# A change to a kernel

A Trainium2 kernel in raw Bass. Each change is traced through the code before it is run; then its result is given, and at the end why.

## The inputs

From the reference program:

~~~python
kernel_name = 'mk_seq_postln_d1_jaxref_r4_1cc643'
_drawn_inputs = setup_inputs
def setup_inputs(seed: int=0):
    np.random.seed(seed)
    _w = jnp.asarray
    def _L0_attn_setup():
        import jax, jax.numpy as jnp
        import numpy as np
        B, T, C = (4, 512, 256)
        H = 16
        D = C // H
        key = jax.random.key(seed)
        k1, k2, k3, k4, k5 = jax.random.split(key, 5)
        s = 0.02
        return {'x': jax.random.normal(k1, (B, T, C), dtype=jnp.float32), 'Wqkv': jax.random.normal(k2, (C, 3 * C), dtype=jnp.float32) * s, 'bqkv': jnp.zeros((3 * C,), dtype=jnp.float32), 'Wout': jax.random.normal(k3, (C, C), dtype=jnp.float32) * s, 'bout': jnp.zeros((C,), dtype=jnp.float32)}
    _L0_attn_in = _L0_attn_setup()
    def _L0_ffn_setup():
        import jax, jax.numpy as jnp
        import numpy as np
        D_IN, D_HID = (256, 1024)
        def _ternary(key, shape):
            return jax.random.randint(key, shape, -1, 2).astype(jnp.float32)
        def _tlin(x, w, s):
            return jnp.einsum('bsi,oi->bso', x, w) * s
        key = jax.random.key(seed)
        ks = jax.random.split(key, 12)
        inv = lambda fan: 1.0 / np.sqrt(fan).astype(np.float32)
        return {'x': jax.random.normal(ks[0], (4, 512, D_IN), dtype=jnp.float32), 'w1_w': _ternary(ks[1], (D_HID, D_IN)), 'w1_s': jax.random.uniform(ks[2], (D_HID,), dtype=jnp.float32) * inv(D_IN), 'w2_w': _ternary(ks[3], (D_HID, D_IN)), 'w2_s': jax.random.uniform(ks[4], (D_HID,), dtype=jnp.float32) * inv(D_IN), 'h1_w': _ternary(ks[5], (D_HID, D_HID)), 'h1_s': jax.random.uniform(ks[6], (D_HID,), dtype=jnp.float32) * inv(D_HID), 'h2_w': _ternary(ks[7], (D_HID, D_HID)), 'h2_s': jax.random.uniform(ks[8], (D_HID,), dtype=jnp.float32) * inv(D_HID), 'w3_w': _ternary(ks[9], (D_IN, D_HID)), 'w3_s': jax.random.uniform(ks[10], (D_IN,), dtype=jnp.float32) * inv(D_HID)}
    _L0_ffn_in = _L0_ffn_setup()
    _d = {'L0_attn_x': _L0_attn_in['x'], 'L0_attn_Wqkv': _L0_attn_in['Wqkv'], 'L0_attn_bqkv': _L0_attn_in['bqkv'], 'L0_attn_Wout': _L0_attn_in['Wout'], 'L0_attn_bout': _L0_attn_in['bout'], 'L0_ffn_w1_w': _L0_ffn_in['w1_w'], 'L0_ffn_w1_s': _L0_ffn_in['w1_s'], 'L0_ffn_w2_w': _L0_ffn_in['w2_w'], 'L0_ffn_w2_s': _L0_ffn_in['w2_s'], 'L0_ffn_h1_w': _L0_ffn_in['h1_w'], 'L0_ffn_h1_s': _L0_ffn_in['h1_s'], 'L0_ffn_h2_w': _L0_ffn_in['h2_w'], 'L0_ffn_h2_s': _L0_ffn_in['h2_s'], 'L0_ffn_w3_w': _L0_ffn_in['w3_w'], 'L0_ffn_w3_s': _L0_ffn_in['w3_s']}
    _x0 = _d['L0_attn_x']
    _d['L0_attn_x'] = jax.random.normal(jax.random.fold_in(jax.random.key(seed), 1), (16, 512, 256), dtype=_x0.dtype)
    del _x0
    return _d
def setup_inputs(seed=0):
    import zlib
    import numpy as np
    out = dict(_drawn_inputs(seed))
    spreads = {'L0_attn_bqkv': (0.0, 0.1), 'L0_attn_bout': (0.0, 0.1)}
    factors = {'L0_attn_Wqkv': 4.786,
     'L0_ffn_w1_w': 8.0,
     'L0_ffn_w1_s': 8.0,
     'L0_ffn_w2_w': 8.0,
     'L0_ffn_w2_s': 8.0,
     'L0_ffn_h1_w': 8.0,
     'L0_ffn_h1_s': 8.0,
     'L0_ffn_h2_w': 8.0,
     'L0_ffn_h2_s': 8.0,
     'L0_ffn_w3_w': 8.0,
     'L0_ffn_w3_s': 8.0}
    for name, (base, spread) in spreads.items():
        noise = np.random.default_rng([zlib.crc32(name.encode()), seed]).standard_normal(out[name].shape)
        drawn = base * np.exp(spread * noise) if base else spread * noise
        out[name] = jnp.asarray(drawn.astype(out[name].dtype))
    for name, factor in factors.items():
        out[name] = (out[name] * factor).astype(out[name].dtype)
    return out
~~~

## The kernel

This version passes the check below. Parts that the changes do not touch are left out, as marked.

~~~python
from contextlib import ExitStack
import numpy as np
import concourse.bass as bass
from concourse import mybir
F32 = mybir.dt.float32
F32R = mybir.dt.float32r
BF16 = mybir.dt.bfloat16
I32 = mybir.dt.int32
ACT = mybir.ActivationFunctionType
ALU = mybir.AluOpType
AX_X = mybir.AxisListType.X
P = 128
B, T, C = 16, 512, 256
H = 16
D = C // H
HID = 1024
SCALE = float(D) ** -0.5
EPS = 1e-5
NEG = -3.0e38
PIECE = 2048
LOW_BITS = 0xFFF
CB = C // P
KB = HID // P
TB = T // P
HALF = T // 2
G = 4
NG = H // G
PAIRS = G // 2
PARTS = 3
SROWS = 4 * D
NM_ROWS = 2 * G
VW = D + 1
EXP_UNITS = [0, 4, 8, 10, 11]
MISC = 3
ORDER = """
# ... lines 36 to 79 left out
HEAD_ORDER = """
# ... lines 81 to 104 left out
FIRST_ORDER = """
max:0:1:3:0 exp:0:0:0 exp:0:0:1 table:0:Exp:0 max:0:1:3:1 exp:0:0:2 table:0:Gelu:1 y:-1:0:0 exp:0:0:3
exp:0:0:4 exp:0:0:5 exp:0:0:6 exp:0:0:7 pv:0:0:0 exp:0:0:8 max:0:1:3:2 max:0:1:3:3 exp:0:0:9 max:0:1:2:0
exp:0:0:10 max:0:1:2:1 pv:0:0:1 max:0:1:2:2 max:0:1:2:3 y:-1:0:1 y:-1:1:0 max:0:1:1:0 pv:0:0:2 pv:0:0:3
max:0:1:1:1 o_out:0:0 stack:0:2 y:-1:1:1 max:0:1:1:2 max:0:1:1:3 max:0:1:0:0 max:0:1:0:1 max:0:1:0:2
max:0:1:0:3 neg_split:0:1 ln1_stats:-1 neg_max:0:1 table:0:Exp:2 qk:0:3 load_xT:1 ln1:-1 exp:0:1:0 exp:0:1:1
max:0:2:3:0 exp:0:1:2 max:0:2:3:1 exp:0:1:3 max:0:2:3:2 x1_turn:-1:0 max:0:2:3:3 exp:0:1:4 x1_turn:-1:1
exp:0:1:5 pv:0:1:0 exp:0:1:6 exp:0:1:7 weight_flag:0
"""
def plan(order):
    def value(word):
        return int(word) if word.lstrip("-").isdigit() else word
    steps = [[value(w) for w in entry.split(":")] for entry in order.split()]
    return [(s[0], s[1], tuple(s[2:])) for s in steps]
STEPS = plan(ORDER)
HEAD = plan(HEAD_ORDER)
FIRST = plan(FIRST_ORDER)
PARTED = {"h1": 2, "h2": 2, "ffn_out": 1, "y": 1}
def bank_of(kind, off, args):
    return (kind, off, args[:PARTED[kind]]) if kind in PARTED else (kind, off, args)
def ring_banks(plan_steps):
    at, banks = 0, {}
    for kind, off, args in plan_steps:
        if kind == "den_turn":
            keys = [(kind, off, (m,)) for m in range(CB)]
        elif kind in ("qk", "v", "gu", "x1_turn", "neg_max", "bias", "weight_flag") or kind in PARTED:
            keys = [bank_of(kind, off, args)]
        else:
            keys = []
        for key in keys:
            if key not in banks:
                banks[key] = at % MISC
                at += 1
    return banks
BANKS = ring_banks(STEPS)
BANKS["weight_flag", 0, ()] = BANKS["gu", -1, (0, 0)]
HEAD_BANKS = ring_banks(HEAD)
def qk_before(half):
    first = next(n for n, s in enumerate(STEPS) if s[0] == "gu" and s[2][0] == half)
    return sum(s[0] == "qk" for s in STEPS[:first]) - sum(s[0] == "qk" and s[1] == 0 for s in STEPS)
def gated_before(g):
    at = next(n for n, s in enumerate(STEPS) if s[0] == "qk" and s[2] == (g,))
    return sum(s[0] == "ffn_hi" for s in STEPS[:at])
def steps_of(i):
    if i == 0:
        return HEAD
    steps = [s for s in STEPS if i is None or 0 <= i + s[1] < B]
    return FIRST + [s for s in steps if s not in FIRST] if i == 1 else steps
def banks_of(steps):
    return HEAD_BANKS if steps is HEAD else BANKS
def over(nc, base, name, shape, dt):
    return nc.alloc_sbuf_tensor_at(name, shape, dt, offset=base)
def build(nc, x, xT, w_qk, w_v, w_out, w_ffn, cols_in, b_out, s3, out):
    with ExitStack() as ctx:
        def sb(name, shape, dt=F32):
            return ctx.enter_context(nc.sbuf_tensor(name, shape, dt))
        def psum(name, shape):
            return ctx.enter_context(nc.psum_tensor(name, shape, F32))
        def sem(name):
            return ctx.enter_context(nc.semaphore(name))
        def dram(name, shape):
            return nc.dram_tensor(name, shape, F32, kind="Internal").ap()
        W1 = sb("W1", [P, CB, HID], F32R)
        W2 = sb("W2", [P, CB, HID], F32R)
        H1 = sb("H1", [P, KB, HID], F32R)
        H2 = sb("H2", [P, KB, HID], F32R)
        W3 = sb("W3", [P, KB, C], F32R)
        FFN = (W1, W2, H1, H2, W3)
        Wqk = sb("Wqk", [P, CB, NG, P])
        Wv = sb("Wv", [P, CB, C])
        Wout = sb("Wout", [P, CB, C])
        Qs = sb("Qs", [P, 2, PAIRS, 2, T], F32R)
        Ks = sb("Ks", [P, 2, PAIRS, T], F32R)
        Vo = sb("Vo", [P, TB, H, VW])
        o_at = nc.sbuf_base
        Osb = sb("Osb", [P, T])
        th = over(nc, o_at, "th", [P, 2, HALF], F32)
        rec = over(nc, o_at, "rec", [4 * H, T], F32R)
        dn = over(nc, o_at, "dn", [P, H * T // P], F32)
        rc = over(nc, o_at + 4 * H * T // P, "rc", [P, 2, H * T // P], F32R)
        Oc = sb("Oc", [P, CB, T])
        low_at = nc.sbuf_base
        Xhi = sb("Xhi", [P, KB, HALF], F32R)
        low = over(nc, low_at, "low_bits", [P, PIECE], I32)
        xlo_at = nc.sbuf_base
        Xlo = sb("Xlo", [P, KB, HALF], F32R)
        y_at = nc.sbuf_base
        Yhi = sb("Yhi", [P, KB, HALF], F32R)
        Ylo = sb("Ylo", [P, KB, HALF], F32R)
        x1_at = nc.sbuf_base
        x1Thi = sb("x1Thi", [P, CB, T], F32R)
        x1Tlo = sb("x1Tlo", [P, CB, T], F32R)
        full_h = sb("full_h", [P, HALF])
        Kx = over(nc, xlo_at, "Kx", [P, 2, PAIRS, T], F32R)
        Qx = over(nc, y_at, "Qx", [P, 2, PAIRS, 2, T], F32R)
        cx = over(nc, x1_at, "cx", [P, 2, 2, T], F32R)
        xz = sb("xz", [P, 2, TB, C])
        probs_a = sb("probs_a", [P, PAIRS, 2, T])
        probs_b = sb("probs_b", [P, PAIRS, 2, T - P])
        c_at = nc.sbuf_base
        c_own = sb("c", [P, 2, T], F32R)
        full_g = over(nc, c_at, "full_g", [P, 2, HALF], F32)
        xTs = sb("xTs", [P, CB, T])
        n_at = nc.sbuf_base
        nm = sb("nm", [NM_ROWS, T], F32R)
        sel = over(nc, n_at, "sel", [4 * H, CB, P], F32R)
        mask = sb("mask", [P, T], BF16)
        ident = sb("ident", [P, P], F32R)
# ... lines 213 to 216 left out
        s1_c, s2_c, sh1_c, sh2_c = (cols[:, 8 * n:8 * n + 8] for n in (1, 2, 3, 4))
# ... lines 218 to 236 left out
        PIECES = [(n, k) for n, w in enumerate(FFN) for k in range(0, w.shape[1], PIECE // w.shape[2])]
# ... lines 238 to 246 left out
        f_ready, y_ready, r_ready = map(sem, ("f_ready", "y_ready", "r_ready"))
        qk_hi, exp_done, tanh_done, x_hi, h_full = map(sem, ("qk_hi", "exp_done", "tanh_done", "x_hi", "h_full"))
        o_out, nm_done, x1_hi, v_copied = map(sem, ("o_out", "nm_done", "x1_hi", "v_copied"))
        qk_lo, m_done, m_split, gated, ffn_full, h_lo = map(sem, ("qk_lo", "m_done", "m_split", "gated", "ffn_full", "h_lo"))
        x1_lo, rc_done, o_norm, ln1, ln2 = map(sem, ("x1_lo", "rc_done", "o_norm", "ln1", "ln2"))
        mask_done, x_lo, xr_ready, ln1_pow, ln2_pow = map(sem, ("mask_done", "x_lo", "xr_ready", "ln1_pow", "ln2_pow"))
# ... lines 253 to 256 left out
        TABLES = sum(kind == "table" for kind, _, _ in STEPS)
        HEAD_TABLES = sum(kind == "table" for kind, _, _ in HEAD)
        SAVES = 16 * 4
        N_CONSTS = 10
        def need(eng, s, n):
            if not (isinstance(n, int) and n <= 0):
                eng.wait_ge(s, n)
        def held(eng):
            eng.sem_inc(passed, 1)
        def pipeline(eng, body):
            for i in (0, 1, 2):
                body(i, steps_of(i), i % 2)
            with nc.Fori(3, B - 2, 2, engines=bass.OrderedEngineSet([eng.engine]), hint_back_edge=True) as i:
                for n in range(2):
                    body(i + n, steps_of(None), (3 + n) % 2)
            for i in (B - 1, B, B + 1):
                body(i, steps_of(i), i % 2)
        def stacks(steps, off, g):
            if steps is HEAD and off == 0 and g >= 2:
                return Qx[:, g - 2], Kx[:, g - 2]
            return Qs[:, g % 2], Ks[:, g % 2]
        def stack_landed(steps, off, b, g):
            if steps is HEAD and off == 0:
                return stack_in[g], 64
            return stack_in[g % 2], (b * 2 + g // 2) * 64
        def saving(steps, off, b, g):
            if steps is HEAD and off == 0:
                return head_saved[g], SAVES
            return qk_saved, ((b - 1) * NG + g + 1) * SAVES
        def halves(steps, off, g):
            return cx[:, g - 1] if steps is HEAD and off == 0 and g in (1, 2) else c_own
        def e_of(g, kt, p):
            return (g * TB + kt) * PAIRS + p
        def unit_of(g, kt, p):
            last = EXP_UNITS[kt] + (2 * p + 1 if kt < 2 else p if kt == 2 else 0)
            return g * EXP_UNITS[-1] + last
        def heads_of(u):
            kt = next(k for k in range(TB) if u < EXP_UNITS[k + 1])
            n = u - EXP_UNITS[kt]
            return kt, ([(n // 2, n % 2)] if kt < 2 else [(n, s) for s in range(2)] if kt == 2 else
                        [(p, s) for p in range(PAIRS) for s in range(2)])
        def pairs_done(u):
            kt, heads = heads_of(u)
            return kt, [p for p, s in heads if s == 1]
        def probs_of(kt, p):
            return (probs_b if kt % 2 else probs_a)[:, p]
        HEADS = NG * TB * G
        UNITS = NG * EXP_UNITS[-1]
        def u_of(kind, half, j):
            return (2 * half + (kind == "h2")) * KB + j
        def e_cols(kt):
            return T - kt * P
        def m_cols(t):
            return (t + 1) * P
        def piece(p):
            n, k = PIECES[p]
            blocks = PIECE // FFN[n].shape[2]
            return n, slice(k, k + blocks), slice(k * P, (k + blocks) * P)
        def save_halves(queue, c, g, saved):
            q_rows, k_rows = slice(0, G * D), slice(G * D, P)
            queue.dma_start(qk_d[g, q_rows, 0], c[q_rows, 0]).then_inc(saved, 16)
            queue.dma_start(qk_d[g, q_rows, 1:3], c[q_rows]).then_inc(saved, 16)
            queue.dma_start(qk_d[g, k_rows, 0:2], c[k_rows]).then_inc(saved, 16)
            queue.dma_start(qk_d[g, k_rows, 2], c[k_rows, 0]).then_inc(saved, 16)
        block = ctx.enter_context(nc.Block())
        @block.sync
        def _(sp):
# ... lines 324 to 330 left out
            def move(i, steps, odd):
                for kind, off, a in steps:
# ... lines 333 to 347 left out
                    elif kind == "stack":
                        g, = a
                        Q, K = stacks(steps, off, g)
# ... lines 351 to 365 left out
                    elif kind == "neg_max":
                        g, = a
                        Q, _ = stacks(steps, off, g)
# ... lines 369 to 404 left out
        def _(pool):
# ... lines 406 to 409 left out
            pool.wait_ge(consts, 2)
            nc.gpsimd.memset(probs_a[2 * H:4 * H, 0, 0, 0:C], 0.0).then_inc(consts, 1)
            pool.wait_ge(consts, 3)
            nc.gpsimd.memset(minus_half, -0.5).then_inc(consts, 1)
            nc.gpsimd.memset(ones_c, 1.0).then_inc(consts, 1)
            nc.gpsimd.memset(Vo[:], 1.0).then_inc(consts, 1)
            pool.wait_ge(consts, 6)
            nc.gpsimd.affine_select(out=eye, in_=eye, compare_op=ALU.not_equal, fill=1.0, base=0,
# ... lines 418 to 425 left out
            pool.wait_ge(consts, N_CONSTS)
            nc.gpsimd.memset(Qx[:].bitcast(F32), 0.0).then_inc(pads_x, 1)
            nc.gpsimd.memset(Kx[:].bitcast(F32), 1.0).then_inc(pads_x, 1)
            pool.wait_ge(pads_x, 2)
            def work(i, steps, odd):
                for kind, off, a in steps:
# ... lines 432 to 436 left out
                            pool.wait_ge(exp_done, b * UNITS + g * EXP_UNITS[-1] + u + 1)
                            held(pool)
                        for p in pairs:
                            tri_p = probs_of(kt, p)[:, :, 0:P]
                            nc.gpsimd.affine_select(out=tri_p, in_=tri_p, compare_op=ALU.is_ge, fill=0.0, base=0,
                                                    pattern=[[0, 2], [1, P]], channel_multiplier=-1).then_inc(mask_done, 1)
                    elif kind == "ffn_hi":
                        half, j = a
                        pool.wait_ge(x_hi, b * (2 * KB) + half * KB + j + 1)
                        nc.gpsimd.tensor_tensor(Xlo[:, j], full_g[:, j % 2], Xhi[:, j].bitcast(F32),
                                                ALU.subtract).then_inc(x_lo, 1)
                    elif kind == "load_x":
                        if isinstance(b, int) and b == 0:
                            pool.wait_ge(bias_done, 1)
                        pool.wait_ge(x_in, (b + 1) * 16)
                        for t in range(TB):
                            row = xz[:, (odd + off) % 2, t]
                            add_b = nc.gpsimd.tensor_tensor(row, row, b_tot[:], ALU.add)
                        add_b.then_inc(xr_ready, 1)
                    elif kind == "ln1_stats":
                        pool.wait_ge(ln1, b * LN1 + 6)
                        nc.gpsimd.tensor_tensor(rs1, rs1, minus_half, ALU.pow).then_inc(ln1_pow, 1)
                    elif kind == "ln2":
                        half, = a
                        pool.wait_ge(ln2, b * LN2 + 6 * half + 5)
                        nc.gpsimd.tensor_tensor(rs2, rs2, minus_half[:, 0:2], ALU.pow).then_inc(ln2_pow, 1)
            pipeline(pool, work)
        @block.scalar
        def _(act):
            act.wait_ge(consts, 5)
            def work(i, steps, odd):
                BANKS = banks_of(steps)
                for kind, off, a in steps:
# ... lines 470 to 518 left out
                    elif kind == "v":
# ... lines 520 to 524 left out
                        nc.scalar.activation(
                            Vo[:, kt, :, 0:D], ring[:, BANKS[kind, off, a], 0:C].rearrange("p (h d) -> p h d", d=D),
                            ACT.Copy).then_inc(v_copied, 1)
                    elif kind == "o_out":
                        g, = a
# ... lines 530 to 533 left out
                        elif g % 2:
                            need(act, ffn_full, (b - 1) * (2 * KB) + (g + 1) // 2 * KB)
                        nc.scalar.activation(Osb[:], pO[:], ACT.Copy).then_inc(o_out, 1)
                    elif kind == "x1_turn":
                        c, = a
# ... lines 539 to 541 left out
                        need(act, gu_ready, b * (2 * KB))
                        nc.scalar.activation(x1Thi[:, c], ring[:, BANKS[kind, off, a]], ACT.Copy).then_inc(x1_hi, 1)
                    elif kind == "gu":
                        half, j = a
                        n = half * KB + j
                        act.wait_ge(gu_ready, b * (2 * KB) + n + 1)
                        need(act, ffn_full, b * (2 * KB) + n - 1)
                        if j == 0:
                            groups = (b + 1) * NG + 2 * half + 1
                            act.wait_ge(o_moved, (min(groups, B * NG) if isinstance(b, int) else groups) * 80)
                        nc.scalar.activation(th[:, j % 2], ring[:, BANKS[kind, off, a], 0:HALF], ACT.Tanh,
                                             scale=s1_c[:, j:j + 1]).then_inc(tanh_done, 1)
                    elif kind == "ffn_hi":
                        half, j = a
                        act.wait_ge(ffn_full, b * (2 * KB) + half * KB + j + 1)
                        need(act, f_ready, b * 2 + half)
                        nc.scalar.activation(Xhi[:, j], full_g[:, j % 2], ACT.Copy).then_inc(x_hi, 1)
                    elif kind == "table":
                        name, n = a
                        need(act, tables, n if isinstance(b, int) and b == 0 else HEAD_TABLES + (b - 1) * TABLES + n)
                        nc.scalar.activation(loaded, ones_c[0:1],
                                             ACT.Exp if name == "Exp" else ACT.Gelu).then_inc(tables, 1)
                    elif kind == "h_act":
                        kind, half, j = a
                        u = u_of(kind, half, j)
                        act.wait_ge(h_ready, b * 32 + u + 1)
                        need(act, h_lo, b * 32 + u)
                        src = ring[:, BANKS[kind, off, (half, j)], 0:HALF]
                        if kind == "h1":
                            hi, sc = Yhi[:, j], sh1_c[:, j:j + 1]
                        else:
                            hi, sc = Xhi[:, j], sh2_c[:, j:j + 1]
                        nc.scalar.activation(hi, src, ACT.Gelu, scale=sc)
                        nc.scalar.activation(full_h[:], src, ACT.Gelu, scale=sc).then_inc(h_full, 1)
            pipeline(act, work)
        @block.vector
        def _(dve):
            nc.vector.memset(pO[:], 0.0)
            nc.vector.memset(ring[:], 0.0).then_inc(zeroed, 1)
            nc.vector.memset(Qs[:].bitcast(F32), 0.0).then_inc(pads, 1)
            nc.vector.memset(Ks[:].bitcast(F32), 1.0).then_inc(pads, 1)
            eye = probs_a[:, 0, 1, 0:P]
            def work(i, steps, odd):
                BANKS = banks_of(steps)
                for kind, off, a in steps:
                    b = i + off
                    if kind == "columns":
# ... lines 589 to 591 left out
                        nc.vector.tensor_copy(sel[2 * H:4 * H].rearrange("h c n -> h (c n)"),
                                              probs_a[2 * H:4 * H, 0, 0, 0:C])
                        nc.vector.tensor_scalar(s1_c, s1_c, 0.5, None, ALU.mult).then_inc(cols_set, 1)
                        for c in range(CB):
                            spread = nc.vector.tensor_scalar(th[:, c, 0:P], eye, 0.0, bv_c[:, c:c + 1], ALU.mult, ALU.add)
# ... lines 597 to 600 left out
                    elif kind == "bias":
                        dve.wait_ge(rows_in, 32)
                        dve.wait_ge(bias_ready, 1)
                        nc.vector.tensor_tensor(b_tot[:], ring[:, BANKS[kind, off, a], 0:C], b_tot[:], ALU.add).then_inc(bias_done, 1)
                    elif kind == "weight_test":
                        n, blocks, _ = piece(a[0])
# ... lines 607 to 627 left out
                    elif kind == "neg_split":
# ... lines 629 to 631 left out
                        top, rest = mhl[:, :, 0:G], mhl[:, :, G:2 * G]
                        nc.vector.tensor_scalar(top, mx[:], -1.0, None, ALU.mult).then_inc(m_split, 1)
                        dve.wait_ge(m_split, 2 * (b * NG + g) + 1)
                        nc.vector.scalar_tensor_tensor(out=rest, in0=mx[:], scalar=-1.0, in1=top.bitcast(F32),
                                                       op0=ALU.mult, op1=ALU.subtract).then_inc(m_split, 1)
                    elif kind == "qk":
                        g, = a
                        c = halves(steps, off, g)
                        dve.wait_ge(qk_hi, b * NG + g + 1)
                        nc.vector.scalar_tensor_tensor(
                            out=c[:, 1], in0=ring[:, BANKS[kind, off, a]], scalar=bqk_c[:, g:g + 1],
                            in1=c[:, 0].bitcast(F32), op0=ALU.add, op1=ALU.subtract).then_inc(qk_lo, 1)
                    elif kind == "x1_turn":
                        c, = a
# ... lines 646 to 648 left out
                        nc.vector.tensor_tensor(x1Tlo[:, c], ring[:, BANKS[kind, off, a]], x1Thi[:, c].bitcast(F32),
                                                ALU.subtract).then_inc(x1_lo, 1)
                    elif kind == "gu":
                        half, j = a
# ... lines 653 to 658 left out
                        if j == 0:
                            saved = (b + 1) * NG + qk_before(half)
                            dve.wait_ge(qk_saved, (min(saved, (B - 1) * NG) if isinstance(b, int) else saved) * SAVES)
                        need(dve, x_lo, n - 1)
                        nc.vector.scalar_tensor_tensor(out=full_g[:, j % 2], in0=gate,
                                                       scalar=s2_c[:, j:j + 1], in1=th[:, j % 2],
                                                       op0=ALU.mult, op1=ALU.mult).then_inc(ffn_full, 1)
                    elif kind == "h_rest":
                        layer, half, j = a
                        u = u_of(layer, half, j)
                        dve.wait_ge(h_full, b * 32 + u + 1)
                        hi, lo = (Yhi[:, j], Ylo[:, j]) if layer == "h1" else (Xhi[:, j], Xlo[:, j])
                        nc.vector.tensor_tensor(lo, full_h[:], hi.bitcast(F32), ALU.subtract).then_inc(h_lo, 1)
                    elif kind == "rec_save":
                        dve.wait_ge(den_in, (b + 1) * 16)
                        need(dve, rec_saved, b * 16)
                        nc.vector.reciprocal(dn[:], dn[:]).then_inc(rc_done, 1)
                        dve.wait_ge(rc_done, b * 3 + 1)
                        nc.vector.tensor_copy(rc[:, 0], dn[:]).then_inc(rc_done, 1)
                        dve.wait_ge(rc_done, b * 3 + 2)
                        nc.vector.tensor_tensor(rc[:, 1], dn[:], rc[:, 0].bitcast(F32), ALU.subtract).then_inc(rc_done, 1)
                    elif kind == "den_turn":
                        for m in range(CB):
# ... lines 682 to 684 left out
                    elif kind == "y" and a[1]:
# ... lines 686 to 690 left out
                        nc.vector.tensor_tensor(two, ring[:, BANKS[bank_of(kind, off, a)]].rearrange("p (t c) -> p t c", c=C),
                                                two, ALU.add).then_inc(ln1, 1)
                        dve.wait_ge(ln1, b * LN1 + 2 * half + 1)
                        for t in (2 * half, 2 * half + 1):
                            st = nc.vector.bn_stats(st1[:, t], xr[:, t])
                        st.then_inc(ln1, 1)
                    elif kind == "ln1_stats":
                        dve.wait_ge(ln1, b * LN1 + 4)
                        held(dve)
                        for t in range(TB):
                            mv = nc.vector.bn_aggr(mv1[:, t], st1[:, t])
                        mv.then_inc(ln1, 1)
                        dve.wait_ge(ln1, b * LN1 + 5)
                        nc.vector.tensor_scalar(rs1, mv1[:, :, 1], EPS, None, ALU.add).then_inc(ln1, 1)
                    elif kind == "ln1":
                        xr = xz[:, (odd + off) % 2]
# ... lines 707 to 711 left out
                    elif kind == "ffn_out" and a[1]:
# ... lines 713 to 715 left out
                        two = xz[:, (odd + off) % 2, 2 * half:2 * half + 2]
                        dve.wait_ge(f_ready, b * 2 + half + 1)
                        for t in range(2):
                            scaled = nc.vector.tensor_tensor(f[:, t], f[:, t], s3b[:], ALU.mult)
                        scaled.then_inc(ln2, 1)
                        dve.wait_ge(ln2, at + 1)
                        nc.vector.tensor_tensor(two, f, two, ALU.add).then_inc(ln2, 1)
                    elif kind == "ln2_stats":
                        half, = a
                        at = b * LN2 + 6 * half
                        dve.wait_ge(ln2, at + 2)
                        for t in range(2):
                            st = nc.vector.bn_stats(st2[:, t], xz[:, (odd + off) % 2, 2 * half + t])
                        st.then_inc(ln2, 1)
                        dve.wait_ge(ln2, at + 3)
                        held(dve)
                        for t in range(2):
                            mv = nc.vector.bn_aggr(mv2[:, t], st2[:, t])
                        mv.then_inc(ln2, 1)
                        dve.wait_ge(ln2, at + 4)
                        nc.vector.tensor_scalar(rs2, mv2[:, :, 1], EPS, None, ALU.add).then_inc(ln2, 1)
                    elif kind == "ln2":
                        half, = a
                        dve.wait_ge(ln2_pow, b * 2 + half + 1)
                        for t in range(2):
                            out_row = xz[:, (odd + off) % 2, 2 * half + t]
                            row = nc.vector.tensor_scalar(out_row, out_row, mv2[:, t, 0:1], rs2[:, t:t + 1],
                                                          ALU.subtract, ALU.mult)
                        row.then_inc(ln2, 1)
            pipeline(dve, work)
        @block.tensor
        def _(pe):
            RELEASE = {
                "qk": lambda g: (qk_lo, NG, g + 1),
                "v": lambda kt: (v_copied, TB, kt + 1),
                "gu": lambda half, j: (ffn_full, 2 * KB, half * KB + j + 1),
                "h1": lambda half, j: (h_full, 32, u_of("h1", half, j) + 1),
                "h2": lambda half, j: (h_full, 32, u_of("h2", half, j) + 1),
                "ffn_out": lambda half: (ln2, LN2, 6 * half + 2),
                "y": lambda half: (ln1, LN1, 2 * half + 1),
                "x1_turn": lambda c: (x1_lo, CB, c + 1),
                "neg_max": lambda g: (nm_done, NG, g + 1),
                "den_turn": lambda m: (o_norm, CB, m + 1),
                "bias": lambda: (bias_done, 0, 1),
                "weight_flag": lambda: (flag_set, 0, 1),
            }
            def iteration(i, steps, odd, taken, general, ends=True):
                BANKS = banks_of(steps)
                def bank(kind, off, a, first=True):
                    n = BANKS[kind, off, a]
                    if not first:
                        return ring[:, n]
                    if n in taken:
                        last, last_off, last_a = taken[n]
                        s, per, nth = RELEASE[last](*last_a)
                        pe.wait_ge(s, (i + last_off) * per + nth)
                    taken[n] = (kind, off, a)
                    return ring[:, n]
                def parts(w, act):
                    return (w.bitcast(F32), act.bitcast(F32)) if general else (w, act)
                for kind, off, a in steps:
                    b = i + off
                    if kind == "exp":
                        g, u = a
                        kt, heads = heads_of(u)
                        n, nth = e_cols(kt), g * EXP_UNITS[-1] + u
                        Q, K = stacks(steps, off, g)
                        if u == 0:
                            pe.wait_ge(nm_in, (b * NG + g + 1) * 64)
                        need(pe, exp_done, b * UNITS + nth - 1)
                        for p in sorted({p for p, _ in heads}):
# ... lines 787 to 792 left out
                    elif kind == "max":
                        g, t, h = a
                        n = m_cols(t)
                        Q, K = stacks(steps, off, g)
                        nth = b * HEADS + (g * TB + TB - 1 - t) * G + h
                        if t == TB - 1 and h == 0:
                            pe.wait_ge(*stack_landed(steps, off, b, g))
                        need(pe, m_done, nth - 1)
                        nc.tensor.matmul(pM[:, h % 2, 0:n], Q[:, h // 2, h % 2, t * P:(t + 1) * P],
                                         K[:, h // 2, 0:n], start=True, stop=True).then_inc(m_ready, 1)
                    elif kind == "neg_max":
                        g, = a
                        pe.wait_ge(m_split, 2 * (b * NG + g + 1))
                        to = bank(kind, off, a)
                        for t in range(TB):
# ... lines 808 to 856 left out
                    elif kind == "den_turn":
                        pe.wait_ge(rec_in, (b + 1) * 16)
                        for m in range(CB):
                            to = bank(kind, off, (m,))
                            nc.tensor.matmul(to, sel[2 * H:4 * H, m], rec[2 * H:4 * H], start=True, stop=True).then_inc(r_ready, 1)
                    elif kind == "y":
                        half, t = a
                        if half == 0 and t == 0:
                            pe.wait_ge(o_norm, (b + 1) * CB)
                        to = bank(kind, off, (half,), t == 0)
                        tok = slice((2 * half + t) * P, (2 * half + t + 1) * P)
# ... lines 868 to 872 left out
                    elif kind == "x1_turn":
                        c, = a
                        pe.wait_ge(ln1, (b + 1) * LN1)
                        to = bank(kind, off, a)
                        for t in range(TB):
                            mm = nc.tensor.transpose(to[:, t * P:(t + 1) * P], xz[:, (odd + off) % 2, t, c * P:(c + 1) * P], ident[:].bitcast(F32))
                        mm.then_inc(xt_ready, 1)
                    elif kind == "gu":
                        half, j = a
                        pe.wait_ge(x1_lo, (b + 1) * CB)
                        tok = slice(half * HALF, (half + 1) * HALF)
                        to = bank(kind, off, a)
                        for n, W in enumerate((W1, W2)):
                            for c in range(CB):
                                for X in (x1Thi, x1Tlo):
                                    w, x_part = parts(W[:, c, j * P:(j + 1) * P], X[:, c, tok])
                                    mm = nc.tensor.matmul(to[:, n * HALF:(n + 1) * HALF], w, x_part,
                                                          start=(c == 0 and X is x1Thi),
                                                          stop=(c == CB - 1 and X is x1Tlo))
                        mm.then_inc(gu_ready, 1)
                    elif kind in ("h1", "h2"):
                        half, j, part = a
                        W, src = (H1, (Xhi, Xlo)) if kind == "h1" else (H2, (Yhi, Ylo))
                        s, n = (x_lo, b * (2 * KB) + (half + 1) * KB) if kind == "h1" else (h_lo, b * 32 + half * 16 + KB)
                        to = bank(kind, off, (half, j), part == 0)[:, 0:HALF]
                        for k in range(part * KB // 2, (part + 1) * KB // 2):
                            if j == 0 and k in (0, KB // 2, KB - 2, KB - 1):
                                pe.wait_ge(s, n - {0: 4, 4: 2, 6: 1, 7: 0}[k])
                            for m, X in enumerate(src):
                                w, x_part = parts(W[:, k, j * P:(j + 1) * P], X[:, k])
                                mm = nc.tensor.matmul(to, w, x_part, start=(k == 0 and m == 0),
                                                      stop=(k == KB - 1 and m == 1))
                        if part:
                            mm.then_inc(h_ready, 1)
                    elif kind == "ffn_out":
                        half, t = a
                        to = bank(kind, off, (half,), t == 0)
                        tok = slice(t * P, (t + 1) * P)
                        for k in range(KB):
                            if t == 0 and k in (0, KB // 2, KB - 1):
                                pe.wait_ge(h_lo, b * 32 + half * 16 + 2 * KB - {0: 4, 4: 1, 7: 0}[k])
                            for m, X in enumerate((Xhi, Xlo)):
                                w, x_part = parts(W3[:, k], X[:, k, tok])
                                mm = nc.tensor.matmul(to[:, t * C:(t + 1) * C], x_part, w,
                                                      start=(k == 0 and m == 0), stop=(k == KB - 1 and m == 1))
                        if t:
                            mm.then_inc(f_ready, 1)
                if ends:
                    for n, (kind, off, a) in taken.items():
                        taken[n] = (kind, off - 1, a)
            def ffn_iterations(taken, general):
                iteration(1, first[split:], 1, taken, general)
                iteration(2, steps_of(2), 0, taken, general)
                with nc.Fori(3, B - 2, 2, engines=bass.OrderedEngineSet([pe.engine]), hint_back_edge=True) as i:
                    for n in range(2):
                        iteration(i + n, steps_of(None), (3 + n) % 2, taken, general)
                for i in (B - 1, B, B + 1):
                    iteration(i, steps_of(i), i % 2, taken, general)
# ... lines 931 to 940 left out
def kernel(**inputs):
# ... lines 942 to 966 left out
    args = {n: nc.dram_tensor(f"in_{n}", v.shape, F32, kind="ExternalInput").ap() for n, v in arrays.items()}
    out = nc.dram_tensor("out_0", (B, T, C), F32, kind="ExternalOutput").ap()
# ... lines 969 to 973 left out
~~~

## The check

Each version is built for the chip and then run in the instruction-level simulator with its race detector on. The run must end, and the outputs must be finite and agree with the reference within bounds. A version can fail by a data race, a semaphore race, a deadlock, NaN or inf, wrong values, a read of memory that it has not written, or a refusal by the build. The simulator fills memory that was never written with NaN and refuses most reads of bytes that still belong to an earlier tile.

## Change 1, to the kernel above

~~~diff
--- before.py
+++ after.py
@@ -111,6 +111,37 @@
 max:0:2:3:0 exp:0:1:2 max:0:2:3:1 exp:0:1:3 max:0:2:3:2 x1_turn:-1:0 max:0:2:3:3 exp:0:1:4 x1_turn:-1:1
 exp:0:1:5 pv:0:1:0 exp:0:1:6 exp:0:1:7 weight_flag:0
 """
+TAIL_ORDER = """
+y:-1:0:0 y:-1:0:1 y:-1:1:0 y:-1:1:1 h2:-2:1:0:0 h2:-2:1:0:1 h_act:-2:h2:1:0 h_rest:-2:h2:1:0 ln1_stats:-1
+h2:-2:1:1:0 h2:-2:1:1:1 h_act:-2:h2:1:1 h_rest:-2:h2:1:1 h2:-2:1:2:0 h2:-2:1:2:1 h_act:-2:h2:1:2
+h_rest:-2:h2:1:2 ln1:-1 h2:-2:1:3:0 h2:-2:1:3:1 h_act:-2:h2:1:3 h_rest:-2:h2:1:3 h2:-2:1:4:0 h2:-2:1:4:1
+h_act:-2:h2:1:4 h_rest:-2:h2:1:4 x1_turn:-1:0 h2:-2:1:5:0 h2:-2:1:5:1 h_act:-2:h2:1:5 h_rest:-2:h2:1:5
+x1_turn:-1:1 h2:-2:1:6:0 h2:-2:1:6:1 h_act:-2:h2:1:6 h_rest:-2:h2:1:6 h2:-2:1:7:0 h2:-2:1:7:1 h_act:-2:h2:1:7
+h_rest:-2:h2:1:7 gu:-1:0:0 gu:-1:0:1 ffn_out:-2:1:0 ffn_hi:-1:0:0 ffn_out:-2:1:1 gu:-1:0:2 ffn_hi:-1:0:1
+gu:-1:0:3 ffn_hi:-1:0:2 gu:-1:0:4 ffn_hi:-1:0:3 ln2_stats:-2:1 gu:-1:0:5 ffn_hi:-1:0:4 ln2:-2:1 gu:-1:0:6
+ffn_hi:-1:0:5 gu:-1:0:7 ffn_hi:-1:0:6 gu:-1:1:0 ffn_hi:-1:0:7 gu:-1:1:1 ffn_hi:-1:1:0 gu:-1:1:2 ffn_hi:-1:1:1
+gu:-1:1:3 ffn_hi:-1:1:2 gu:-1:1:4 ffn_hi:-1:1:3 gu:-1:1:5 ffn_hi:-1:1:4 gu:-1:1:6 ffn_hi:-1:1:5 gu:-1:1:7
+ffn_hi:-1:1:6 ffn_hi:-1:1:7 h1:-1:0:0:0 h1:-1:0:0:1 h_act:-1:h1:0:0 h_rest:-1:h1:0:0 h1:-1:0:1:0 h1:-1:0:1:1
+h_act:-1:h1:0:1 h_rest:-1:h1:0:1 h1:-1:0:2:0 h1:-1:0:2:1 h_act:-1:h1:0:2 h_rest:-1:h1:0:2 h1:-1:0:3:0
+h1:-1:0:3:1 h_act:-1:h1:0:3 h_rest:-1:h1:0:3 h1:-1:0:4:0 h1:-1:0:4:1 h_act:-1:h1:0:4 h_rest:-1:h1:0:4
+h1:-1:0:5:0 h1:-1:0:5:1 h_act:-1:h1:0:5 h_rest:-1:h1:0:5 h1:-1:0:6:0 h1:-1:0:6:1 h_act:-1:h1:0:6
+h_rest:-1:h1:0:6 h1:-1:0:7:0 h1:-1:0:7:1 h_act:-1:h1:0:7 h_rest:-1:h1:0:7 h1:-1:1:0:0 h1:-1:1:0:1
+h_act:-1:h1:1:0 h_rest:-1:h1:1:0 h1:-1:1:1:0 h1:-1:1:1:1 h_act:-1:h1:1:1 h_rest:-1:h1:1:1 h1:-1:1:2:0
+h1:-1:1:2:1 h_act:-1:h1:1:2 h_rest:-1:h1:1:2 h1:-1:1:3:0 h1:-1:1:3:1 h_act:-1:h1:1:3 h_rest:-1:h1:1:3
+h1:-1:1:4:0 h1:-1:1:4:1 h_act:-1:h1:1:4 h_rest:-1:h1:1:4 h1:-1:1:5:0 h1:-1:1:5:1 h_act:-1:h1:1:5
+h_rest:-1:h1:1:5 h1:-1:1:6:0 h1:-1:1:6:1 h_act:-1:h1:1:6 h_rest:-1:h1:1:6 h1:-1:1:7:0 h1:-1:1:7:1
+h_act:-1:h1:1:7 h_rest:-1:h1:1:7 h2:-1:0:0:0 h2:-1:0:0:1 h_act:-1:h2:0:0 h_rest:-1:h2:0:0 h2:-1:0:1:0
+h2:-1:0:1:1 h_act:-1:h2:0:1 h_rest:-1:h2:0:1 h2:-1:0:2:0 h2:-1:0:2:1 h_act:-1:h2:0:2 h_rest:-1:h2:0:2
+h2:-1:0:3:0 h2:-1:0:3:1 h_act:-1:h2:0:3 h_rest:-1:h2:0:3 h2:-1:0:4:0 h2:-1:0:4:1 h_act:-1:h2:0:4
+h_rest:-1:h2:0:4 h2:-1:0:5:0 h2:-1:0:5:1 h_act:-1:h2:0:5 h_rest:-1:h2:0:5 h2:-1:0:6:0 h2:-1:0:6:1
+h_act:-1:h2:0:6 h_rest:-1:h2:0:6 h2:-1:0:7:0 h2:-1:0:7:1 h_act:-1:h2:0:7 h_rest:-1:h2:0:7 h2:-1:1:0:0
+h2:-1:1:0:1 h_act:-1:h2:1:0 h_rest:-1:h2:1:0 h2:-1:1:1:0 h2:-1:1:1:1 h_act:-1:h2:1:1 h_rest:-1:h2:1:1
+h2:-1:1:2:0 h2:-1:1:2:1 h_act:-1:h2:1:2 h_rest:-1:h2:1:2 h2:-1:1:3:0 h2:-1:1:3:1 h_act:-1:h2:1:3
+h_rest:-1:h2:1:3 h2:-1:1:4:0 h2:-1:1:4:1 h_act:-1:h2:1:4 h_rest:-1:h2:1:4 h2:-1:1:5:0 h2:-1:1:5:1
+h_act:-1:h2:1:5 h_rest:-1:h2:1:5 h2:-1:1:6:0 h2:-1:1:6:1 h_act:-1:h2:1:6 h_rest:-1:h2:1:6 ffn_out:-1:0:0
+h2:-1:1:7:0 h2:-1:1:7:1 h_act:-1:h2:1:7 h_rest:-1:h2:1:7 ffn_out:-1:0:1 ln2_stats:-1:0 ln2:-1:0 ffn_out:-1:1:0
+ffn_out:-1:1:1 ln2_stats:-1:1 ln2:-1:1
+"""
 def plan(order):
     def value(word):
         return int(word) if word.lstrip("-").isdigit() else word
@@ -119,6 +150,7 @@
 STEPS = plan(ORDER)
 HEAD = plan(HEAD_ORDER)
 FIRST = plan(FIRST_ORDER)
+TAIL = plan(TAIL_ORDER)
 PARTED = {"h1": 2, "h2": 2, "ffn_out": 1, "y": 1}
 def bank_of(kind, off, args):
     return (kind, off, args[:PARTED[kind]]) if kind in PARTED else (kind, off, args)
@@ -139,6 +171,7 @@
 BANKS = ring_banks(STEPS)
 BANKS["weight_flag", 0, ()] = BANKS["gu", -1, (0, 0)]
 HEAD_BANKS = ring_banks(HEAD)
+TAIL_BANKS = ring_banks(TAIL)
 def qk_before(half):
     first = next(n for n, s in enumerate(STEPS) if s[0] == "gu" and s[2][0] == half)
     return sum(s[0] == "qk" for s in STEPS[:first]) - sum(s[0] == "qk" and s[1] == 0 for s in STEPS)
@@ -148,10 +181,12 @@
 def steps_of(i):
     if i == 0:
         return HEAD
+    if i is not None and i >= B:
+        return TAIL if i == B else []
     steps = [s for s in STEPS if i is None or 0 <= i + s[1] < B]
     return FIRST + [s for s in steps if s not in FIRST] if i == 1 else steps
 def banks_of(steps):
-    return HEAD_BANKS if steps is HEAD else BANKS
+    return HEAD_BANKS if steps is HEAD else TAIL_BANKS if steps is TAIL else BANKS
 def over(nc, base, name, shape, dt):
     return nc.alloc_sbuf_tensor_at(name, shape, dt, offset=base)
 def build(nc, x, xT, w_qk, w_v, w_out, w_ffn, cols_in, b_out, s3, out):
@@ -173,8 +208,12 @@
         Wqk = sb("Wqk", [P, CB, NG, P])
         Wv = sb("Wv", [P, CB, C])
         Wout = sb("Wout", [P, CB, C])
+        q_at = nc.sbuf_base
         Qs = sb("Qs", [P, 2, PAIRS, 2, T], F32R)
+        k_at = nc.sbuf_base
         Ks = sb("Ks", [P, 2, PAIRS, T], F32R)
+        Xhi_t, Xlo_t = (over(nc, q_at + n * KB * HALF * 4, name, [P, KB, HALF], F32R) for n, name in enumerate(("Xhi_t", "Xlo_t")))
+        Yhi_t = over(nc, k_at, "Yhi_t", [P, KB, HALF], F32R)
         Vo = sb("Vo", [P, TB, H, VW])
         o_at = nc.sbuf_base
         Osb = sb("Osb", [P, T])
@@ -199,7 +238,9 @@
         Qx = over(nc, y_at, "Qx", [P, 2, PAIRS, 2, T], F32R)
         cx = over(nc, x1_at, "cx", [P, 2, 2, T], F32R)
         xz = sb("xz", [P, 2, TB, C])
+        p_at = nc.sbuf_base
         probs_a = sb("probs_a", [P, PAIRS, 2, T])
+        Ylo_t = over(nc, p_at, "Ylo_t", [P, KB, HALF], F32R)
         probs_b = sb("probs_b", [P, PAIRS, 2, T - P])
         c_at = nc.sbuf_base
         c_own = sb("c", [P, 2, T], F32R)
@@ -302,8 +343,13 @@
             return (probs_b if kt % 2 else probs_a)[:, p]
         HEADS = NG * TB * G
         UNITS = NG * EXP_UNITS[-1]
-        def u_of(kind, half, j):
-            return (2 * half + (kind == "h2")) * KB + j
+        def is_last(b):
+            return isinstance(b, int) and b == B - 1
+        def u_of(b, kind, half, j):
+            second = kind == "h2"
+            return ((half + 2 * second) if is_last(b) else (2 * half + second)) * KB + j
+        def operands(b, half):
+            return (Xhi_t, Xlo_t, Yhi_t, Ylo_t) if is_last(b) and half == 0 else (Xhi, Xlo, Yhi, Ylo)
         def e_cols(kt):
             return T - kt * P
         def m_cols(t):
@@ -443,7 +489,8 @@
                     elif kind == "ffn_hi":
                         half, j = a
                         pool.wait_ge(x_hi, b * (2 * KB) + half * KB + j + 1)
-                        nc.gpsimd.tensor_tensor(Xlo[:, j], full_g[:, j % 2], Xhi[:, j].bitcast(F32),
+                        hi, lo, _, _ = operands(b, half)
+                        nc.gpsimd.tensor_tensor(lo[:, j], full_g[:, j % 2], hi[:, j].bitcast(F32),
                                                 ALU.subtract).then_inc(x_lo, 1)
                     elif kind == "load_x":
                         if isinstance(b, int) and b == 0:
@@ -554,8 +601,11 @@
                     elif kind == "ffn_hi":
                         half, j = a
                         act.wait_ge(ffn_full, b * (2 * KB) + half * KB + j + 1)
-                        need(act, f_ready, b * 2 + half)
-                        nc.scalar.activation(Xhi[:, j], full_g[:, j % 2], ACT.Copy).then_inc(x_hi, 1)
+                        if not is_last(b):
+                            need(act, f_ready, b * 2 + half)
+                        elif half:
+                            act.wait_ge(f_ready, b * 2)
+                        nc.scalar.activation(operands(b, half)[0][:, j], full_g[:, j % 2], ACT.Copy).then_inc(x_hi, 1)
                     elif kind == "table":
                         name, n = a
                         need(act, tables, n if isinstance(b, int) and b == 0 else HEAD_TABLES + (b - 1) * TABLES + n)
@@ -563,14 +613,14 @@
                                              ACT.Exp if name == "Exp" else ACT.Gelu).then_inc(tables, 1)
                     elif kind == "h_act":
                         kind, half, j = a
-                        u = u_of(kind, half, j)
+                        u = u_of(b, kind, half, j)
                         act.wait_ge(h_ready, b * 32 + u + 1)
                         need(act, h_lo, b * 32 + u)
                         src = ring[:, BANKS[kind, off, (half, j)], 0:HALF]
                         if kind == "h1":
-                            hi, sc = Yhi[:, j], sh1_c[:, j:j + 1]
+                            hi, sc = operands(b, half)[2][:, j], sh1_c[:, j:j + 1]
                         else:
-                            hi, sc = Xhi[:, j], sh2_c[:, j:j + 1]
+                            hi, sc = operands(b, half)[0][:, j], sh2_c[:, j:j + 1]
                         nc.scalar.activation(hi, src, ACT.Gelu, scale=sc)
                         nc.scalar.activation(full_h[:], src, ACT.Gelu, scale=sc).then_inc(h_full, 1)
             pipeline(act, work)
@@ -665,10 +715,10 @@
                                                        op0=ALU.mult, op1=ALU.mult).then_inc(ffn_full, 1)
                     elif kind == "h_rest":
                         layer, half, j = a
-                        u = u_of(layer, half, j)
+                        u = u_of(b, layer, half, j)
                         dve.wait_ge(h_full, b * 32 + u + 1)
-                        hi, lo = (Yhi[:, j], Ylo[:, j]) if layer == "h1" else (Xhi[:, j], Xlo[:, j])
-                        nc.vector.tensor_tensor(lo, full_h[:], hi.bitcast(F32), ALU.subtract).then_inc(h_lo, 1)
+                        hi, lo = operands(b, half)[2:] if layer == "h1" else operands(b, half)[:2]
+                        nc.vector.tensor_tensor(lo[:, j], full_h[:], hi[:, j].bitcast(F32), ALU.subtract).then_inc(h_lo, 1)
                     elif kind == "rec_save":
                         dve.wait_ge(den_in, (b + 1) * 16)
                         need(dve, rec_saved, b * 16)
@@ -749,8 +799,6 @@
                 "qk": lambda g: (qk_lo, NG, g + 1),
                 "v": lambda kt: (v_copied, TB, kt + 1),
                 "gu": lambda half, j: (ffn_full, 2 * KB, half * KB + j + 1),
-                "h1": lambda half, j: (h_full, 32, u_of("h1", half, j) + 1),
-                "h2": lambda half, j: (h_full, 32, u_of("h2", half, j) + 1),
                 "ffn_out": lambda half: (ln2, LN2, 6 * half + 2),
                 "y": lambda half: (ln1, LN1, 2 * half + 1),
                 "x1_turn": lambda c: (x1_lo, CB, c + 1),
@@ -767,8 +815,11 @@
                         return ring[:, n]
                     if n in taken:
                         last, last_off, last_a = taken[n]
-                        s, per, nth = RELEASE[last](*last_a)
-                        pe.wait_ge(s, (i + last_off) * per + nth)
+                        if last in ("h1", "h2"):
+                            pe.wait_ge(h_full, (i + last_off) * 32 + u_of(i + last_off, last, *last_a) + 1)
+                        else:
+                            s, per, nth = RELEASE[last](*last_a)
+                            pe.wait_ge(s, (i + last_off) * per + nth)
                     taken[n] = (kind, off, a)
                     return ring[:, n]
                 def parts(w, act):
@@ -892,8 +943,9 @@
                         mm.then_inc(gu_ready, 1)
                     elif kind in ("h1", "h2"):
                         half, j, part = a
-                        W, src = (H1, (Xhi, Xlo)) if kind == "h1" else (H2, (Yhi, Ylo))
-                        s, n = (x_lo, b * (2 * KB) + (half + 1) * KB) if kind == "h1" else (h_lo, b * 32 + half * 16 + KB)
+                        W, src = (H1, operands(b, half)[:2]) if kind == "h1" else (H2, operands(b, half)[2:])
+                        s, n = ((x_lo, b * (2 * KB) + (half + 1) * KB) if kind == "h1" else
+                                (h_lo, b * 32 + u_of(b, "h1", half, KB - 1) + 1))
                         to = bank(kind, off, (half, j), part == 0)[:, 0:HALF]
                         for k in range(part * KB // 2, (part + 1) * KB // 2):
                             if j == 0 and k in (0, KB // 2, KB - 2, KB - 1):
@@ -910,8 +962,8 @@
                         tok = slice(t * P, (t + 1) * P)
                         for k in range(KB):
                             if t == 0 and k in (0, KB // 2, KB - 1):
-                                pe.wait_ge(h_lo, b * 32 + half * 16 + 2 * KB - {0: 4, 4: 1, 7: 0}[k])
-                            for m, X in enumerate((Xhi, Xlo)):
+                                pe.wait_ge(h_lo, b * 32 + u_of(b, "h2", half, KB - 1) + 1 - {0: 4, 4: 1, 7: 0}[k])
+                            for m, X in enumerate(operands(b, half)[:2]):
                                 w, x_part = parts(W3[:, k], X[:, k, tok])
                                 mm = nc.tensor.matmul(to[:, t * C:(t + 1) * C], x_part, w,
                                                       start=(k == 0 and m == 0), stop=(k == KB - 1 and m == 1))
~~~

### Trace

1. Hunks in order.
 - `TAIL_ORDER`, `TAIL` and `TAIL_BANKS` are a new step list with its own ring bank map.
 - `steps_of` gives TAIL for i=16 and an empty list for i=17; `banks_of` selects the new map.
 - `Xhi_t` and `Xlo_t` lie over Qs, `Yhi_t` over Ks, `Ylo_t` over probs_a.
 - `is_last`, `u_of(b, ...)` and `operands` change numbering and buffers for batch 15.
 - Pool `ffn_hi`, ACT `ffn_hi` (with its f_ready wait) and `h_act`, and DVE `h_rest` use them.
 - PE: the h1/h2 RELEASE entries move into `bank`; operands and thresholds of h1/h2 and ffn_out change.

2. Sizes. Qs is 2*2*2*512*4 = 16384 B per partition; the two X tiles are 8*256*4 = 8192 B each, at q_at and q_at+8192, so they fit exactly. Ks is 2*2*512*4 = 8192 B, equal to Yhi_t. probs_a is 2*2*512*4 = 8192 B, equal to Ylo_t. No space is added. All are F32R, written by ACT, Pool and DVE as F32R outputs and read by PE, the same roles as before.

3. Does TAIL drop a kind that batch 15 needs? FIRST opens with `y:-1` at i=1, and PE y waits `o_norm, (b + 1) * CB`, so the attention work through den_turn for batch 0 must be in HEAD at offset 0. Steps at -1 therefore start at y. TAIL holds y, ln1_stats, ln1, x1_turn, gu, ffn_hi, h1, h2, h_act, h_rest, ffn_out, ln2_stats and ln2 for batch 15. For batch 14 it holds h2 half 1, ffn_out:1, ln2_stats:1 and ln2:1. ORDER is left out, so whether its -2 steps are exactly those cannot be read directly. The f_ready threshold `b * 2 + half` fits half 0 finishing at -1. The empty i=17 makes sense because batch 15 ends in TAIL.

4. Parity: i=16 has odd=0, so off -1 gives xz slot 1 for batch 15 and off -2 slot 0 for batch 14. Both are right.

5. Unit numbers for batch 15: h1 half 0 is 0..7, h1 half 1 is 8..15, h2 half 0 is 16..23, h2 half 1 is 24..31. TAIL lists them in that order, on PE, ACT and DVE alike. ACT waits `h_ready, b*32+u+1` and h_lo b*32+u. For the first unit that is 481 and 480; 480 is all 32 units of batch 14, whose u=24..31 come earlier in TAIL. The values line up.

6. PE thresholds. h1 half 0 waits x_lo 248-4, -2, -1, 0; half 1 reaches 256. h2 half 0 waits h_lo up to 480+8, half 1 up to 480+16, matching the new numbering. At k=0, 4 done covers k=0..3; at k=4, 6 done covers 4 and 5. ffn_out half 0 waits 480+20, +23, +24: k=0..3, then 4..6, then 7. Half 1 ends at 512. For b=14 the formulas reduce to 16*half+8 and 16*half+16, as before. In the loop b is not an int, so `is_last` is false.

7. Can the ACT write of Xhi_t[0] overtake a read of Qs? ACT waits ffn_full 241; DVE raised it after gu_ready, which PE raised on a gu matmul behind every max and exp matmul of batch 15. The Trainium skill's TensorE page says matmuls start and complete in program order. The DMA writes into Qs and Ks were waited for by PE through `stack_landed` and `nm_in`. Ordered.

8. Yhi_t over Ks is written after h_ready, later still. Ylo_t over probs_a is written by DVE after h_full, hence after PE h1, hence after all pv matmuls; the exp and mask writers of probs_a must precede the pv that reads them. The pv waits are left out. The startup users `eye` and the sel copy are long past.

9. Half 0 of batch 15 skips f_ready. Is Xhi still being read by ffn_out of batch 14? Half 0 goes to Xhi_t, so there is no clash. Half 1 goes to Xhi and ACT waits `f_ready, b * 2` = 30, reached by ffn_out:-2:1:1. Pool follows through x_hi, so Xlo is covered too.

10. Reuse inside batch 15. h2 half 0 rewrites Xhi_t[0] after h_ready of unit 16, when PE has passed all h1 half 0 reads; Pool's read of Xhi_t ended before the x_lo that PE awaited. h2 half 1 rewrites Xhi after all h1 half 1 reads. Yhi_t is read by h2 half 0 and Yhi by h2 half 1; neither is rewritten. ffn_out half 0 reads Xhi_t while h2:1:7 writes Xhi[7], a different tile. No overlap remains.

11. full_g and th. DVE gu n needs x_lo n-1, and Pool reads full_g after ACT's copy, so both readers are done. For half 0 j=0 the o_moved target is min(65, 64)*80, already used; th keeps `ffn_full >= n-1`.

12. Ring banks. TAIL deals y0:0, y1:1, h2 j0:2, j1:0, j2:1, j3:2, j4:0, x1_turn0:1, j5:2, x1_turn1:0, j6:1, j7:2, gu0:0, gu1:1, ffn_out:2, gu2:0, gu3:1, gu4:2. `taken` is keyed by physical bank, so y0 in bank 0 waits for whichever user of i=15 held it, with offset shifted by -1. Does an accumulation or an evacuation straddle i=15 and 16? In TAIL every h_act, h_rest, y and ffn_out follows its matmul under the same offset, and BANKS keys carry the offset. ffn_out:-1:0 has h2:1:7 between its two parts, in the next bank. Its second start=True clears bits over the bank, but the first group is complete and, per the Trainium skill's PSUM page, only bits are cleared, not data.

13. Deadlock. gu4 waits ln2 of batch 14's ffn_out; DVE reaches that step after gu1, with f_ready already raised by PE before gu2. DVE gu2 needs x_lo 241; ACT has ffn_hi 0 ahead of gu 2. ffn_hi:1:0 needs f_ready 30, raised before PE gu2. PE x1_turn:0 needs ln1 complete; DVE does ln1 after h_rest j2, and Pool's pow needs only DVE's earlier ln1_stats. ln2 counts for batch 15: half 0's six increments precede half 1's, since ln2:-1:0 precedes ffn_out:-1:1. No cycle.

14. Other callers. `u_of` gained an argument; all printed callers pass b. `bank` handles h1/h2 before indexing RELEASE. iteration(17, []) only shifts `taken`. Kernel, move and work are partly left out, including the end of SP.

15. Weighing: no fault was found. The riskiest new access is the ACT write of Xhi_t over Qs without f_ready, closed by `act.wait_ge(ffn_full, ...)` through gu_ready. The remaining risk is whether the offset -2 steps of ORDER match TAIL. The forecast is a pass.

Verdict before the run: it passes the check (chance of passing: 86 in 100).

### Result

The version passed the check. It also gave the right result on a Trainium2 chip.

## Why change 1 passed

A near version deadlocked:

~~~text
DeadlockException: Deadlock detected!
simulate(): machine quiescent with 50 timeline(s) still parked — deadlock:
  core 0 I-1999: parked on SemWait { wait: SyncWait { sync_type: semaphore, id: 177, ant_name: Some("ln2"), wait_mode: sem_ge_imm, wait_value: Some(185), wait_reg: None }, receive_overhead_ns: 35 }
  core 0 I-24081: parked on SemWait { wait: SyncWait { sync_type: semaphore, id: 177, ant_name: Some("ln2"), wait_mode: sem_ge_imm, wait_value: Some(182), wait_reg: None }, receive_overhead_ns: 29 }
~~~

From that version to this one:

~~~diff
--- before.py
+++ after.py
@@ -137,7 +137,7 @@
 h_act:-1:h2:0:6 h_rest:-1:h2:0:6 h2:-1:0:7:0 h2:-1:0:7:1 h_act:-1:h2:0:7 h_rest:-1:h2:0:7 h2:-1:1:0:0
 h2:-1:1:0:1 h_act:-1:h2:1:0 h_rest:-1:h2:1:0 h2:-1:1:1:0 h2:-1:1:1:1 h_act:-1:h2:1:1 h_rest:-1:h2:1:1
-h2:-1:1:2:0 h2:-1:1:2:1 h_act:-1:h2:1:2 h_rest:-1:h2:1:2 ffn_out:-1:0:0 h2:-1:1:3:0 h2:-1:1:3:1
-h_act:-1:h2:1:3 h_rest:-1:h2:1:3 h2:-1:1:4:0 h2:-1:1:4:1 h_act:-1:h2:1:4 h_rest:-1:h2:1:4 h2:-1:1:5:0
-h2:-1:1:5:1 h_act:-1:h2:1:5 h_rest:-1:h2:1:5 h2:-1:1:6:0 h2:-1:1:6:1 h_act:-1:h2:1:6 h_rest:-1:h2:1:6
+h2:-1:1:2:0 h2:-1:1:2:1 h_act:-1:h2:1:2 h_rest:-1:h2:1:2 h2:-1:1:3:0 h2:-1:1:3:1 h_act:-1:h2:1:3
+h_rest:-1:h2:1:3 h2:-1:1:4:0 h2:-1:1:4:1 h_act:-1:h2:1:4 h_rest:-1:h2:1:4 h2:-1:1:5:0 h2:-1:1:5:1
+h_act:-1:h2:1:5 h_rest:-1:h2:1:5 h2:-1:1:6:0 h2:-1:1:6:1 h_act:-1:h2:1:6 h_rest:-1:h2:1:6 ffn_out:-1:0:0
 h2:-1:1:7:0 h2:-1:1:7:1 h_act:-1:h2:1:7 h_rest:-1:h2:1:7 ffn_out:-1:0:1 ln2_stats:-1:0 ln2:-1:0 ffn_out:-1:1:0
 ffn_out:-1:1:1 ln2_stats:-1:1 ln2:-1:1
~~~

The place that could most easily break is a ring bank held across both parts of a split `ffn_out`. `PARTED` gives both parts one bank, and `MISC = 3`, so at most two other bank takes fit between them. The passing TAIL puts only `h2:-1:1:7` between `ffn_out:-1:0:0` and `ffn_out:-1:0:1`.

The near version put `ffn_out:-1:0:0` after unit `h2:1:2`, leaving five takes (`h2:1:3` to `h2:1:7`) in between. The third, `h2:1:5`, lands on the bank of `ffn_out`. In `bank`, `RELEASE` gives `(ln2, LN2, 6 * half + 2)`. The wait values fit 12 ln2 increments per batch, so this is 15*12 + 2 = 182, the value in the message. DVE raises it only after f_ready, which PE raises at the later `ffn_out:-1:0:1` (`if t: mm.then_inc(f_ready, 1)`). PE therefore waits on its own future instruction. I-24081 is likely that PE wait. I-1999, at 185 = 180 + 5, is likely Pool's `ln2` step, starved behind it.

The deciding rule comes from the code: a bank is released only by the reader of the last part, so the ring must not return to it before that part is issued. The message confirms the value.

The trace in hindsight. The forecast was right. One remark in step 3 is false: `FIRST` does not open with `y:-1` but with `max:0:1:3:0`, and `y:-1:0:0` comes several entries later; what step 3 draws from it does not depend on that. Step 12 reached the deciding place, "has h2:1:7 between its two parts, in the next bank", but tested only has_written bits there. Step 13 closed "No cycle" without counting bank takes between the parts against `MISC = 3`, so the real risk was closed only in part. Steps 5, 6, 9 and 11 recount correctly: 481, 504, 512, 30, and 64 after the min. Step 3 rested on the left-out ORDER, step 8 on left-out pv waits, and step 7 on DVE's left-out tanh_done wait. The simulator pass settles those doubts for the checker, and the right result on the chip is separate evidence there.

To carry over. When a step list is reordered over a rotating ring of PSUM banks, count the bank takes between the first and last part of every split user, and require fewer takes than the number of banks, because the release waits on the last part.
